# First full raw-Bass version of the audio tower: wavelet tokenizer, linear attention and top-1 expert layer, pipelined over batch pairs on five engines

A Trainium2 kernel in raw Bass, reviewed for correctness before it was run.

## The reference

~~~python
import numpy as np
import jax
import jax.numpy as jnp
def _softmax(x, axis=-1):
    return jax.nn.softmax(x, axis=axis)
def _gelu(x):
    return jax.nn.gelu(x, approximate=True)
def _silu(x):
    return jax.nn.silu(x)
def _sigmoid(x):
    return jax.nn.sigmoid(x)
def _layernorm(x, axis=-1, eps=1e-05):
    m = jnp.mean(x, axis=axis, keepdims=True)
    v = jnp.var(x, axis=axis, keepdims=True)
    return (x - m) / jnp.sqrt(v + eps)
def _scatter_add(tgt, idx, src, axis=0):
    return tgt.at[idx].add(src)
def _segment_sum(src, seg, n):
    return jax.ops.segment_sum(src, seg, n)
kernel_name = 'mk_audio_tower_d1_tok_audfeat1024_r4_bc4ad7'
def setup_inputs(seed: int=0):
    np.random.seed(seed)
    _w = jnp.asarray
    def _rec_inputs():
        import jax
        import jax.numpy as jnp
        _rk = jax.random.key(seed)
        x = 0.00021031 + 1.00007 * jax.random.normal(jax.random.fold_in(_rk, 1), (16, 750, 256), jnp.float32)
        return x
    x = _rec_inputs()
    def _L0_tok_setup():
        import jax, jax.numpy as jnp
        import numpy as np
        DB4_DEC_LO = np.array([-0.010597401784997278, 0.032883011666982945, 0.030841381835986965, -0.18703481171888114, -0.02798376941698385, 0.6308807679295904, 0.7148465705525415, 0.23037781330885523], dtype=np.float64)
        NUM_LEVELS = 2
        def _afb1d_low(y, h0):
            B, D, N = y.shape
            L = h0.shape[0]
            outsize = (N + L - 1) // 2
            p = 2 * (outsize - 1) - N + L
            yp = jnp.pad(y, ((0, 0), (0, 0), (p // 2, p - p // 2)))
            k = jnp.broadcast_to(h0[None, None, :], (D, 1, L))
            return jax.lax.conv_general_dilated(yp, k, window_strides=(2,), padding='VALID', dimension_numbers=('NCH', 'OIH', 'NCH'), feature_group_count=D)
        key = jax.random.key(seed)
        x = jax.random.normal(key, (8, 1024, 256), dtype=jnp.float32)
        h0 = jnp.asarray(DB4_DEC_LO[::-1].copy(), dtype=jnp.float32)
        return {'x': x, 'h0': h0}
    _L0_tok_all = _L0_tok_setup()
    _L0_tok_in = {k: v for k, v in _L0_tok_all.items() if k in ('h0',)}
    del _L0_tok_all
    def _L0_attn_setup():
        import jax, jax.numpy as jnp
        import numpy as np
        NUM_HEADS = 32
        EPS = 1e-15
        key = jax.random.key(seed)
        k1, k2, k3, k4 = jax.random.split(key, 4)
        B, N, C = (8, 1024, 256)
        x = jax.random.normal(k1, (B, N, C), dtype=jnp.float32)
        qkv_weight = jax.random.normal(k2, (3 * C, C), dtype=jnp.float32) * C ** (-0.5)
        proj_weight = jax.random.normal(k3, (C, C), dtype=jnp.float32) * C ** (-0.5)
        proj_bias = jax.random.normal(k4, (C,), dtype=jnp.float32) * 0.01
        return {'x': x, 'qkv_weight': qkv_weight, 'proj_weight': proj_weight, 'proj_bias': proj_bias}
    _L0_attn_all = _L0_attn_setup()
    _L0_attn_in = {k: v for k, v in _L0_attn_all.items() if k in ('qkv_weight', 'proj_weight', 'proj_bias')}
    del _L0_attn_all
    def _L0_ffn_setup():
        import jax, jax.numpy as jnp
        import numpy as np
        B, S, H, E = (2, 2048, 256, 8)
        SCALE = 0.5
        key = jax.random.key(seed)
        k1, k2 = jax.random.split(key)
        x = jax.random.normal(k1, (B, S, H), dtype=jnp.float32)
        gate_w = jax.random.normal(k2, (E, H), dtype=jnp.float32) * 0.02
        coeff = SCALE * (1.0 + 0.05 * jnp.arange(E, dtype=jnp.float32))
        expert_w = coeff[:, None, None] * jnp.eye(H, dtype=jnp.float32)
        return {'x': x, 'gate_w': gate_w, 'expert_w': expert_w}
    _L0_ffn_all = _L0_ffn_setup()
    _L0_ffn_in = {k: v for k, v in _L0_ffn_all.items() if k in ('gate_w', 'expert_w')}
    del _L0_ffn_all
    return {'x': x, 'L0_tok_h0': _L0_tok_in['h0'], 'L0_attn_qkv_weight': _L0_attn_in['qkv_weight'], 'L0_attn_proj_weight': _L0_attn_in['proj_weight'], 'L0_attn_proj_bias': _L0_attn_in['proj_bias'], 'L0_ffn_gate_w': _L0_ffn_in['gate_w'], 'L0_ffn_expert_w': _L0_ffn_in['expert_w']}
def reference(x, L0_tok_h0, L0_attn_qkv_weight, L0_attn_proj_weight, L0_attn_proj_bias, L0_ffn_gate_w, L0_ffn_expert_w):
    import jax
    import jax.numpy as jnp
    def _L0_tok_ref(x, h0):
        import jax, jax.numpy as jnp
        import numpy as np
        DB4_DEC_LO = np.array([-0.010597401784997278, 0.032883011666982945, 0.030841381835986965, -0.18703481171888114, -0.02798376941698385, 0.6308807679295904, 0.7148465705525415, 0.23037781330885523], dtype=np.float64)
        NUM_LEVELS = 2
        def _afb1d_low(y, h0):
            B, D, N = y.shape
            L = h0.shape[0]
            outsize = (N + L - 1) // 2
            p = 2 * (outsize - 1) - N + L
            yp = jnp.pad(y, ((0, 0), (0, 0), (p // 2, p - p // 2)))
            k = jnp.broadcast_to(h0[None, None, :], (D, 1, L))
            return jax.lax.conv_general_dilated(yp, k, window_strides=(2,), padding='VALID', dimension_numbers=('NCH', 'OIH', 'NCH'), feature_group_count=D)
        y = jnp.swapaxes(x, 1, 2)
        for _ in range(NUM_LEVELS):
            y = _afb1d_low(y, h0)
        return jnp.swapaxes(y, 1, 2)
    def _L0_attn_ref(x, qkv_weight, proj_weight, proj_bias):
        import jax, jax.numpy as jnp
        import numpy as np
        NUM_HEADS = 32
        EPS = 1e-15
        B, N, C = x.shape
        H = NUM_HEADS
        D = C // H
        qkv = jax.nn.relu(jnp.einsum('bnc,oc->bno', x, qkv_weight))
        qkv = qkv.reshape(B, N, 3, H, D)
        q, k, v = (qkv[:, :, 0], qkv[:, :, 1], qkv[:, :, 2])
        v_pad = jnp.concatenate([v, jnp.ones((B, N, H, 1), dtype=v.dtype)], axis=-1)
        vk = jnp.einsum('bnhe,bnhd->bhed', v_pad.astype(jnp.float32), k.astype(jnp.float32))
        vk_q = jnp.einsum('bhed,bnhd->bnhe', vk, q.astype(jnp.float32))
        proj_input = (vk_q[..., :D] / (vk_q[..., D:] + EPS)).astype(qkv.dtype)
        proj_input = proj_input.reshape(B, N, C)
        y = jnp.einsum('bnc,oc->bno', proj_input, proj_weight) + proj_bias
        return y
    def _L0_ffn_ref(x, gate_w, expert_w):
        import jax, jax.numpy as jnp
        import numpy as np
        B, S, H, E = (2, 2048, 256, 8)
        SCALE = 0.5
        scores = jnp.einsum('bsh,eh->bse', x, gate_w)
        chosen = jnp.argmax(scores, axis=-1)
        onehot = jax.nn.one_hot(chosen, gate_w.shape[0], dtype=x.dtype)
        expert_out = jnp.einsum('bsh,efh->bsef', x, expert_w)
        return x + jnp.einsum('bsef,bse->bsf', expert_out, onehot)
    h = _L0_tok_ref(x, L0_tok_h0)
    h = h + _L0_attn_ref(_layernorm(h, axis=-1), L0_attn_qkv_weight, L0_attn_proj_weight, L0_attn_proj_bias)
    h = h + _L0_ffn_ref(_layernorm(h, axis=-1), L0_ffn_gate_w, L0_ffn_expert_w)
    return h
_drawn_inputs = setup_inputs
def setup_inputs(seed=0):
    import zlib
    import numpy as np
    out = dict(_drawn_inputs(seed))
    spreads = {}
    factors = {'L0_attn_proj_bias': 6.347, 'L0_ffn_gate_w': 2.9}
    for name, (base, spread) in spreads.items():
        noise = np.random.default_rng([zlib.crc32(name.encode()), seed]).standard_normal(out[name].shape)
        drawn = base * np.exp(spread * noise) if base else spread * noise
        out[name] = jnp.asarray(drawn.astype(out[name].dtype))
    for name, factor in factors.items():
        out[name] = (out[name] * factor).astype(out[name].dtype)
    return out
~~~

## The kernel

A first version; none has passed the check yet.

The kernel runs the whole tower over eight batch pairs. Both wavelet levels are folded into one composite filter applied on TensorE, and attention uses block-diagonal K-V matrices with the denominator as extra columns. The five engine programs overlap the previous, current and next pair in each step, with two SBUF buffers per pair-level tensor and all eight PSUM banks shared by hand. Ordering comes from monotonic semaphores whose wait values are computed from the step index, so the middle steps can run in a hardware loop.

~~~python
from contextlib import ExitStack
import concourse.bass as bass
from concourse import mybir
F32 = mybir.dt.float32
ALU = mybir.AluOpType
ACT = mybir.ActivationFunctionType
AX_X = mybir.AxisListType.X
P = 128
C = 256
KC = C // P
TAPS = 8
GRP = 32
HD = 8
E = 8
EPS = 1e-5
DEN_EPS = 1e-15
def audio_tower(nc, x, h0, wqkvT, wprojT, bias, gateT, wexpT, ident_c, mask_c, tap_c, tie_c, out):
    B, N, _ = x.shape
    NL1 = (N + TAPS - 1) // 2
    NT = (NL1 + TAPS - 1) // 2
    NJ = NT // GRP
    NP = B // 2
    TT = 2 * NT // P
    Q = 2 * NJ
    LEAD = 3 * (TAPS - 2)
    SPAN = 4 * (GRP - 1) + 3 * (TAPS - 1) + 1
    EXTRA = SPAN - P
    FIRST = P - EXTRA
    MID = 2 * (GRP - 1) + TAPS
    NG = C // GRP
    HPG = P // HD
    assert NT % GRP == 0 and (2 * NT) % P == 0 and TT == 3 and FIRST == 4 * GRP - LEAD
    assert FIRST + P * (NJ - 1) == N and NT == 3 * 64
    xp = x.rearrange("(s b) n c -> s n b c", b=2)
    outp = out.rearrange("b t c -> (b t) c").rearrange("(s k p) c -> s p k c", p=P, k=TT)
    with ExitStack() as ctx:
        def sb(name, shape, dt=F32):
            return ctx.enter_context(nc.sbuf_tensor(name, shape, dt))
        def sem(name):
            return ctx.enter_context(nc.semaphore(name))
        def two(name, shape, dt=F32):
            return [sb(f"{name}{i}", shape, dt) for i in range(2)]
        wqkv = sb("wqkv", [P, KC, 3 * C])
        wproj = sb("wproj", [P, KC, C])
        gate = sb("gate", [P, KC, E])
        wexp = sb("wexp", [P, KC, E * C])
        bias_bc = sb("bias_bc", [P, C])
        ident = sb("ident", [P, P])
        mask = sb("mask", [P, P + HPG])
        tie = sb("tie", [P, TT * E])
        taps = sb("taps", [MID, TAPS, 2 * P + GRP])
        h0_bc = sb("h0_bc", [MID, TAPS])
        tap_terms = sb("tap_terms", [MID, TAPS, 2 * P + GRP])
        levels = sb("levels", [MID, 2 * P + GRP])
        filt = sb("filt", [P, 3, GRP])
        eps_t = sb("eps_t", [P, 1])
        xb = two("xb", [P, Q, C])
        h = two("h", [P, TT * C])
        hb = two("hb", [P, TT * C])
        stats1, stats2 = two("stats1_", [P, TT, 6]), two("stats2_", [P, TT, 6])
        mv1, mv2 = two("mv1_", [P, TT, 2]), two("mv2_", [P, TT, 2])
        std1, std2 = two("std1_", [P, TT]), two("std2_", [P, TT])
        rstd1, rstd2 = two("rstd1_", [P, TT]), two("rstd2_", [P, TT])
        xn1 = two("xn1_", [P, TT, C])
        xT = two("xT", [P, KC, TT * P])
        kv = two("kv", [P, 4, 2 * NG, GRP + 1])
        qT = two("qT", [P, KC, TT * P])
        bd = two("bd", [P, 2, KC, P + HPG])
        rden = two("rden", [P, TT, 2 * HPG])
        den = two("den", [P, TT, 2 * HPG])
        att = two("att", [P, TT, C])
        attT = two("attT", [P, KC, TT * P])
        h2 = two("h2_", [P, TT * C])
        xn2 = two("xn2_", [P, TT, C])
        x2T = two("x2T", [P, KC, TT * P])
        acc = two("acc", [P, TT, C])
        score = two("score", [P, TT * E])
        smax = two("smax", [P, TT])
        key = two("key", [P, TT * E])
        kmax = two("kmax", [P, TT])
        onehot = two("onehot", [P, TT * E])
        banks = [ctx.enter_context(nc.psum_tensor(f"bank{i}", [P, 2, 512], F32)) for i in range(2)]
        conv_ps, tr_ps = banks
        conv_flat = conv_ps[:, :, :].rearrange("p a b -> p (a b)")
        b4, b5, b6, b7 = [ctx.enter_context(nc.psum_tensor(f"ps{i}", [P, 512], F32)) for i in range(4, 8)]
        x_loaded = [sem("x_loaded0"), sem("x_loaded1")]
        names = """const_loaded w_loaded stored kv_ones filt_terms filt_levels filt_ps filt_ready
            conv_done h_ready hb_ready stats1_done var1_ready std1_ready rstd1_ready xn1_ready
            t1_done xT_ready kv_done kv_act kv_dve q_done q0_ready q1_ready vk_done bd_ready
            vkq_done den_copied rden_ready att_ready at_done attT_ready proj_done h2_ready
            stats2_done var2_ready std2_ready rstd2_ready xn2_ready t2_done x2T_ready
            score_done score_copied smax_ready eq_ready key_ready kmax_ready onehot_ready
            r_ready ffn_done acc_half ffn_used""".split()
        S = {n: sem(n) for n in names}
        block = ctx.enter_context(nc.Block())
        def run_steps(eng, step):
            step(-1, 1, 1, now=False, prev=False)
            step(0, 0, 1, prev=False)
            step(1, 1, 2)
            step(2, 0, 2)
            with eng.Fori(1, NP // 2 - 1) as i:
                step(i * 2 + 1, 1, i + 2)
                step(i * 2 + 2, 0, i + 2)
            step(NP - 1, 1, 0, nxt=False)
            step(NP, 0, 0, nxt=False, now=False)
        @block.sync
        def _(sp):
            sp.dma_start(taps[:, :, :], tap_c).then_inc(S["const_loaded"], 16)
            sp.dma_start(h0_bc[:, :], h0.rearrange("(a k) -> a k", a=1).to_broadcast([MID, TAPS])).then_inc(S["const_loaded"], 16)
            def load(s, a):
                xs = xp[s]
                sp.dma_start(xb[a][:, 0:Q:NJ, :], xs[0:P, :, :]).then_inc(x_loaded[a], 16)
                for b in range(2):
                    sp.dma_start(xb[a][:, NJ * b + 1:NJ * (b + 1), :],
                                 xs[FIRST:N, b, :].rearrange("(j p) c -> p j c", p=P)).then_inc(x_loaded[a], 16)
            load(0, 0)
            sp.dma_start(ident[:, :], ident_c).then_inc(S["w_loaded"], 16)
            sp.dma_start(mask[:, :], mask_c).then_inc(S["w_loaded"], 16)
            sp.dma_start(tie[:, :], tie_c).then_inc(S["w_loaded"], 16)
            sp.dma_start(bias_bc[:, :], bias.rearrange("(a k) -> a k", a=1).to_broadcast([P, C])).then_inc(S["w_loaded"], 16)
            sp.dma_start(wqkv[:, :, :], wqkvT.rearrange("(k p) o -> p k o", p=P)).then_inc(S["w_loaded"], 16)
            sp.dma_start(wproj[:, :, :], wprojT.rearrange("(k p) o -> p k o", p=P)).then_inc(S["w_loaded"], 16)
            sp.dma_start(gate[:, :, :], gateT.rearrange("(k p) o -> p k o", p=P)).then_inc(S["w_loaded"], 16)
            load(1, 1)
            sp.dma_start(wexp[:, :, :], wexpT.rearrange("(k p) o -> p k o", p=P)).then_inc(S["w_loaded"], 16)
            def step(s, a, now=True, prev=True, nxt=True, more=True):
                if nxt and more:
                    sp.wait_ge(S["conv_done"], s + 2)
                    load(s + 3, 1 - a)
                if prev:
                    sp.wait_ge(S["ffn_used"], 4 * TT * s)
                    sp.dma_start(outp[s - 1], acc[1 - a][:, :, :]).then_inc(S["stored"], 16)
            step(-1, 1, now=False, prev=False)
            step(0, 0, prev=False)
            with sp.Fori(0, NP // 2 - 2) as i:
                step(i * 2 + 1, 1)
                step(i * 2 + 2, 0)
            step(NP - 3, 1, more=False)
            step(NP - 2, 0, more=False)
            step(NP - 1, 1, nxt=False)
            step(NP, 0, nxt=False, now=False)
            sp.wait_ge(S["stored"], 16 * NP)
        @block.gpsimd
        def _(pool):
            for a in range(2):
                nc.gpsimd.memset(kv[a][:, :, :, :], 0.0).then_inc(S["kv_ones"], 1)
            pool.wait_ge(S["kv_ones"], 2)
            for a in range(2):
                nc.gpsimd.memset(kv[a][:, :, NG:, GRP:], 1.0).then_inc(S["kv_ones"], 1)
            pool.wait_ge(S["w_loaded"], 8 * 16)
            def step(s, a, turn, now=True, prev=True, nxt=True):
                if prev:
                    pool.wait_ge(S["xn2_ready"], TT * s)
                    if not (isinstance(s, int) and s < 3):
                        pool.wait_ge(S["stored"], 16 * (s - 2))
                    nc.gpsimd.tensor_tensor(acc[1 - a][:, :, :], h2[1 - a][:, :].rearrange("p (k c) -> p k c", c=C),
                                            xn2[1 - a][:, :, :], ALU.add).then_inc(S["r_ready"], 1)
                if nxt:
                    pool.wait_ge(S["h_ready"], s + 2)
                    if prev:
                        pool.wait_ge(S["h2_ready"], s)
                    for t in range(TT):
                        ins = nc.gpsimd.tensor_tensor(hb[1 - a][:, t * C:(t + 1) * C], h[1 - a][:, t * C:(t + 1) * C],
                                                      bias_bc[:, :], ALU.add)
                    ins.then_inc(S["hb_ready"], 1)
            run_steps(pool, step)
        @block.scalar
        def _(act):
            act.wait_ge(S["filt_ps"], 1)
            nc.scalar.activation(filt[:, :, :], b4[:, 0:3 * GRP].rearrange("p (m o) -> p m o", o=GRP), ACT.Copy).then_inc(S["filt_ready"], 1)
            def step(s, a, turn, now=True, prev=True, nxt=True):
                n = 1 - a
                if now:
                    act.wait_ge(S["kv_ones"], 4)
                    act.wait_ge(S["kv_done"], TT * s + 1)
                    nc.scalar.activation(kv[a][:, 0, :, 0:GRP], b5[:, :].rearrange("p (g c) -> p g c", c=GRP), ACT.Relu).then_inc(S["kv_act"], 1)
                    act.wait_ge(S["kv_done"], TT * s + 3)
                    nc.scalar.activation(kv[a][:, 3, :, 0:GRP], b7[:, :].rearrange("p (g c) -> p g c", c=GRP), ACT.Relu).then_inc(S["kv_act"], 1)
                    act.wait_ge(S["q_done"], KC * s + 2)
                    nc.scalar.activation(qT[a][:, 1, :], b5[:, 0:TT * P], ACT.Relu).then_inc(S["q1_ready"], 1)
                if prev:
                    act.wait_ge(S["var2_ready"], s)
                    nc.scalar.activation(std2[n][:, :], mv2[n][:, :, 1], ACT.Sqrt, bias=eps_t[:, 0:1]).then_inc(S["std2_ready"], 1)
                if nxt:
                    act.wait_ge(S["conv_done"], s + 2)
                    if prev:
                        act.wait_ge(S["hb_ready"], s)
                    nc.scalar.activation(h[n][:, :], conv_flat[:, 0:TT * C], ACT.Copy).then_inc(S["h_ready"], 1)
                    act.wait_ge(S["var1_ready"], s + 2)
                    nc.scalar.activation(std1[n][:, :], mv1[n][:, :, 1], ACT.Sqrt, bias=eps_t[:, 0:1]).then_inc(S["std1_ready"], 1)
                    act.wait_ge(S["t1_done"], s + 2)
                    if prev:
                        act.wait_ge(S["q_done"], KC * s)
                    nc.scalar.activation(xT[n][:, :, :], tr_ps[:, :, 0:TT * P], ACT.Copy).then_inc(S["xT_ready"], 1)
                if prev:
                    act.wait_ge(S["t2_done"], s)
                    nc.scalar.activation(x2T[n][:, :, :], conv_ps[:, :, 0:TT * P], ACT.Copy).then_inc(S["x2T_ready"], 1)
                if now:
                    for m, bank in enumerate((b4, b5)):
                        act.wait_ge(S["at_done"], KC * s + m + 1)
                        nc.scalar.activation(attT[a][:, m, :], bank[:, 0:TT * P], ACT.Copy).then_inc(S["attT_ready"], 1)
            run_steps(act, step)
        @block.vector
        def _(dve):
            nc.vector.memset(eps_t[:, :], EPS)
            dve.wait_ge(S["const_loaded"], 32)
            for k in range(TAPS):
                nc.vector.tensor_scalar(tap_terms[:, k, :], taps[:, k, :], h0_bc[:, k:k + 1], None, ALU.mult).then_inc(S["filt_terms"], 1)
            dve.wait_ge(S["filt_terms"], TAPS)
            nc.vector.tensor_reduce(levels[:, :], tap_terms[:, :, :].rearrange("p k x -> p x k"), AX_X, ALU.add).then_inc(S["filt_levels"], 1)
            dve.wait_ge(S["w_loaded"], 8 * 16)
            def norm(src, dst, st, mv, std, rstd, cnt, stats_done, var_ready, std_ready, rstd_ready, ready):
                for t in range(TT):
                    nc.vector.bn_stats(st[:, t, :], src[:, t * C:(t + 1) * C]).then_inc(S[stats_done], 1)
                for t in range(TT):
                    dve.wait_ge(S[stats_done], TT * cnt - TT + t + 1)
                    ins = nc.vector.bn_aggr(mv[:, t, :], st[:, t, :])
                ins.then_inc(S[var_ready], 1)
                dve.wait_ge(S[std_ready], cnt)
                nc.vector.reciprocal(rstd[:, :], std[:, :]).then_inc(S[rstd_ready], 1)
                dve.wait_ge(S[rstd_ready], cnt)
                for t in range(TT):
                    nc.vector.tensor_scalar(dst[:, t, :], src[:, t * C:(t + 1) * C], mv[:, t, 0:1], rstd[:, t:t + 1],
                                            ALU.subtract, ALU.mult).then_inc(S[ready], 1)
            def step(s, a, turn, now=True, prev=True, nxt=True):
                n = 1 - a
                if now:
                    dve.wait_ge(S["kv_ones"], 4)
                    dve.wait_ge(S["kv_done"], TT * s + 2)
                    nc.vector.tensor_scalar_max(kv[a][0:64, 1, :, 0:GRP], b6[0:64, :].rearrange("p (g c) -> p g c", c=GRP), 0.0)
                    nc.vector.tensor_scalar_max(kv[a][64:P, 2, :, 0:GRP], b6[64:P, :].rearrange("p (g c) -> p g c", c=GRP), 0.0).then_inc(S["kv_dve"], 1)
                    dve.wait_ge(S["q_done"], KC * s + 1)
                    nc.vector.tensor_scalar_max(qT[a][:, 0, :], b4[:, 0:TT * P], 0.0).then_inc(S["q0_ready"], 1)
                if prev:
                    dve.wait_ge(S["proj_done"], s)
                    dve.wait_ge(S["hb_ready"], s)
                    nc.vector.tensor_tensor(h2[n][:, 0:2 * C], b6[:, :], hb[n][:, 0:2 * C], ALU.add)
                    nc.vector.tensor_tensor(h2[n][:, 2 * C:3 * C], b7[:, 0:C], hb[n][:, 2 * C:3 * C], ALU.add).then_inc(S["h2_ready"], 1)
                    dve.wait_ge(S["h2_ready"], s)
                    norm(h2[n], xn2[n], stats2[n], mv2[n], std2[n], rstd2[n], s,
                         "stats2_done", "var2_ready", "std2_ready", "rstd2_ready", "xn2_ready")
                if now:
                    dve.wait_ge(S["vk_done"], s + 1)
                    if prev:
                        dve.wait_ge(S["vkq_done"], TT * s)
                    vk = b4[:, 0:4 * (GRP + 1)].rearrange("p (m e) -> p m e", e=GRP + 1)
                    for b in range(2):
                        for m in range(KC):
                            i = KC * b + m
                            nc.vector.tensor_tensor(bd[a][:, b, m, 0:P].rearrange("p (g e) -> p g e", e=GRP),
                                                    vk[:, i:i + 1, 0:GRP].to_broadcast([P, P // GRP, GRP]),
                                                    mask[:, 0:P].rearrange("p (g e) -> p g e", e=GRP), ALU.mult)
                    for b in range(2):
                        for m in range(KC):
                            i = KC * b + m
                            ins = nc.vector.tensor_scalar(bd[a][:, b, m, P:], mask[:, P:], vk[:, i, GRP:GRP + 1], None, ALU.mult)
                    ins.then_inc(S["bd_ready"], 1)
                if nxt:
                    dve.wait_ge(S["h_ready"], s + 2)
                    norm(h[n], xn1[n], stats1[n], mv1[n], std1[n], rstd1[n], s + 2,
                         "stats1_done", "var1_ready", "std1_ready", "rstd1_ready", "xn1_ready")
                if now:
                    for t, bank in enumerate((b5, b6, b7)):
                        nd = bank[:, 0:KC * (P + HPG)].rearrange("p (m e) -> p m e", e=P + HPG)
                        dve.wait_ge(S["vkq_done"], TT * s + t + 1)
                        nc.vector.tensor_scalar_add(den[a][:, t, :].rearrange("p (m e) -> p m e", e=HPG), nd[:, :, P:], DEN_EPS).then_inc(S["den_copied"], 1)
                        dve.wait_ge(S["den_copied"], TT * s + t + 1)
                        nc.vector.reciprocal(rden[a][:, t, :], den[a][:, t, :]).then_inc(S["rden_ready"], 1)
                        dve.wait_ge(S["rden_ready"], TT * s + t + 1)
                        for m in range(KC):
                            ins = nc.vector.tensor_tensor(
                                att[a][:, t, m * P:(m + 1) * P].rearrange("p (g e) -> p g e", e=HD),
                                nd[:, m, 0:P].rearrange("p (g e) -> p g e", e=HD),
                                rden[a][:, t, m * HPG:(m + 1) * HPG].rearrange("p (g o) -> p g o", o=1).to_broadcast([P, HPG, HD]),
                                ALU.mult)
                        ins.then_inc(S["att_ready"], 1)
                if prev:
                    sc3 = score[n][:, :].rearrange("p (t e) -> p t e", e=E)
                    k3 = key[n][:, :].rearrange("p (t e) -> p t e", e=E)
                    o3 = onehot[n][:, :].rearrange("p (t e) -> p t e", e=E)
                    def spread(v):
                        return v[:, :].rearrange("p (t o) -> p t o", o=1).to_broadcast([P, TT, E])
                    dve.wait_ge(S["score_done"], s)
                    nc.vector.tensor_copy(score[n][:, :], b6[:, 0:TT * E]).then_inc(S["score_copied"], 1)
                    dve.wait_ge(S["score_copied"], s)
                    nc.vector.tensor_reduce(smax[n][:, :], sc3, AX_X, ALU.max).then_inc(S["smax_ready"], 1)
                    dve.wait_ge(S["smax_ready"], s)
                    nc.vector.tensor_tensor(k3, sc3, spread(smax[n]), ALU.is_equal).then_inc(S["eq_ready"], 1)
                    dve.wait_ge(S["eq_ready"], s)
                    nc.vector.tensor_tensor(key[n][:, :], key[n][:, :], tie[:, :], ALU.mult).then_inc(S["key_ready"], 1)
                    dve.wait_ge(S["key_ready"], s)
                    nc.vector.tensor_reduce(kmax[n][:, :], k3, AX_X, ALU.max).then_inc(S["kmax_ready"], 1)
                    dve.wait_ge(S["kmax_ready"], s)
                    nc.vector.tensor_tensor(o3, k3, spread(kmax[n]), ALU.is_equal).then_inc(S["onehot_ready"], 1)
                    dve.wait_ge(S["onehot_ready"], s)
                    dve.wait_ge(S["r_ready"], s)
                    c = 0
                    for t in range(TT):
                        for e2 in range(E // 2):
                            bank = (b6, b7)[c % 2]
                            dve.wait_ge(S["ffn_done"], 4 * TT * (s - 1) + c + 1)
                            for j in range(2):
                                e = 2 * e2 + j
                                ins = nc.vector.scalar_tensor_tensor(
                                    acc[n][:, t, :], bank[:, j * C:(j + 1) * C], onehot[n][:, t * E + e:t * E + e + 1],
                                    acc[n][:, t, :], ALU.mult, ALU.add)
                                if j == 0:
                                    ins.then_inc(S["acc_half"], 1)
                                    dve.wait_ge(S["acc_half"], 4 * TT * (s - 1) + c + 1)
                            ins.then_inc(S["ffn_used"], 1)
                            dve.wait_ge(S["ffn_used"], 4 * TT * (s - 1) + c + 1)
                            c += 1
            run_steps(dve, step)
        @block.tensor
        def _(pe):
            pe.wait_ge(S["filt_levels"], 1)
            second = levels[:, 2 * P:]
            nc.tensor.matmul(b4[:, 0:GRP], levels[:, LEAD:LEAD + P], second, start=True, stop=True)
            nc.tensor.matmul(b4[:, GRP:2 * GRP], levels[:, 0:P], second, start=True, stop=True)
            nc.tensor.matmul(b4[:, 2 * GRP:3 * GRP], levels[:, P:2 * P], second, start=True, stop=True).then_inc(S["filt_ps"], 1)
            pe.wait_ge(S["filt_ready"], 1)
            def conv(a, x_count):
                pe.wait_ge(x_loaded[a], x_count)
                for t in range(TT):
                    for g in range(4):
                        q = 4 * t + g
                        ins = nc.tensor.matmul(conv_flat[GRP * g:GRP * (g + 1), t * C:(t + 1) * C],
                                               filt[:, 0 if q % NJ == 0 else 1, :], xb[a][:, q, :],
                                               start=True, stop=q % NJ in (0, NJ - 1), tile_position=(0, GRP * g))
                    for g in range(4):
                        q = 4 * t + g
                        if q % NJ not in (0, NJ - 1):
                            ins = nc.tensor.matmul(conv_flat[GRP * g:GRP * (g + 1), t * C:(t + 1) * C],
                                                   filt[:, 2, :], xb[a][:, q + 1, :],
                                                   start=False, stop=True, tile_position=(0, GRP * g))
                ins.then_inc(S["conv_done"], 1)
            def flip(dst, src, s_ready, base):
                for t in range(TT):
                    pe.wait_ge(S[s_ready], base + t + 1)
                    for m in range(KC):
                        ins = nc.tensor.transpose(dst(m)[:, t * P:(t + 1) * P], src[:, t, m * P:(m + 1) * P], ident[:, :])
                return ins
            def step(s, a, turn, now=True, prev=True, nxt=True):
                n = 1 - a
                if now:
                    pe.wait_ge(S["xT_ready"], s + 1)
                    if prev:
                        pe.wait_ge(S["attT_ready"], KC * s)
                    for t, bank in enumerate((b5, b6, b7)):
                        if prev and t == 1:
                            pe.wait_ge(S["ffn_used"], 4 * TT * (s - 1))
                        for k in range(KC):
                            ins = nc.tensor.matmul(bank[:, :], xT[a][:, k, t * P:(t + 1) * P], wqkv[:, k, C:],
                                                   start=k == 0, stop=k == KC - 1)
                        ins.then_inc(S["kv_done"], 1)
                    for m, bank in enumerate((b4, b5)):
                        if m == 1:
                            pe.wait_ge(S["kv_act"], 2 * s + 1)
                        for k in range(KC):
                            ins = nc.tensor.matmul(bank[:, 0:TT * P], wqkv[:, k, m * P:(m + 1) * P], xT[a][:, k, :],
                                                   start=k == 0, stop=k == KC - 1)
                        ins.then_inc(S["q_done"], 1)
                if prev:
                    pe.wait_ge(S["attT_ready"], KC * s)
                    if now:
                        pe.wait_ge(S["kv_dve"], s + 1)
                        pe.wait_ge(S["kv_act"], 2 * s + 2)
                    else:
                        pe.wait_ge(S["ffn_used"], 4 * TT * (s - 1))
                    for t in range(TT):
                        o = b6[:, t * C:(t + 1) * C] if t < 2 else b7[:, 0:C]
                        for k in range(KC):
                            ins = nc.tensor.matmul(o, attT[n][:, k, t * P:(t + 1) * P], wproj[:, k, :],
                                                   start=k == 0, stop=k == KC - 1)
                    ins.then_inc(S["proj_done"], 1)
                if nxt:
                    if prev and not (isinstance(s, int) and s < 2):
                        pe.wait_ge(S["x2T_ready"], s - 1)
                    conv(n, 48 * turn)
                if now:
                    pe.wait_ge(S["kv_act"], 2 * s + 2)
                    pe.wait_ge(S["kv_dve"], s + 1)
                    pe.wait_ge(S["q0_ready"], s + 1)
                    for b in range(2):
                        for m in range(KC):
                            i = KC * b + m
                            for k, seg in enumerate(((0, 1), (3, 2))[b]):
                                for g in range(4):
                                    ins = nc.tensor.matmul(b4[GRP * g:GRP * (g + 1), i * (GRP + 1):(i + 1) * (GRP + 1)],
                                                           kv[a][:, seg, 4 * m + g, 0:GRP], kv[a][:, seg, NG + 4 * m + g, :],
                                                           start=k == 0, stop=k == 1, tile_position=(0, GRP * g))
                    ins.then_inc(S["vk_done"], 1)
                if nxt:
                    flip(lambda m: tr_ps[:, m, :], xn1[n], "xn1_ready", TT * (s + 1)).then_inc(S["t1_done"], 1)
                if now:
                    pe.wait_ge(S["bd_ready"], s + 1)
                    pe.wait_ge(S["q1_ready"], s + 1)
                    if prev:
                        pe.wait_ge(S["h2_ready"], s)
                    for t, bank in enumerate((b5, b6, b7)):
                        for m in range(KC):
                            o = bank[:, m * (P + HPG):(m + 1) * (P + HPG)]
                            if t == 1:
                                for b in range(2):
                                    ins = nc.tensor.matmul(o[64 * b:64 * b + 64, :], qT[a][:, m, P + 64 * b:P + 64 * b + 64],
                                                           bd[a][:, b, m, :], start=True, stop=True, tile_position=(0, 64 * b))
                            else:
                                ins = nc.tensor.matmul(o, qT[a][:, m, t * P:(t + 1) * P], bd[a][:, t // 2, m, :],
                                                       start=True, stop=True)
                        ins.then_inc(S["vkq_done"], 1)
                if prev:
                    if nxt:
                        pe.wait_ge(S["h_ready"], s + 2)
                    flip(lambda m: conv_ps[:, m, :], xn2[n], "xn2_ready", TT * (s - 1)).then_inc(S["t2_done"], 1)
                if now:
                    for m, bank in enumerate((b4, b5)):
                        pe.wait_ge(S["att_ready"], TT * s + TT)
                        for t in range(TT):
                            ins = nc.tensor.transpose(bank[:, t * P:(t + 1) * P], att[a][:, t, m * P:(m + 1) * P], ident[:, :])
                        ins.then_inc(S["at_done"], 1)
                if prev:
                    pe.wait_ge(S["x2T_ready"], s)
                    if now:
                        pe.wait_ge(S["att_ready"], TT * s + TT)
                    else:
                        pe.wait_ge(S["h2_ready"], s)
                    for t in range(TT):
                        for k in range(KC):
                            ins = nc.tensor.matmul(b6[:, t * E:(t + 1) * E], x2T[n][:, k, t * P:(t + 1) * P], gate[:, k, :],
                                                   start=k == 0, stop=k == KC - 1)
                    ins.then_inc(S["score_done"], 1)
                    pe.wait_ge(S["score_copied"], s)
                    c = 0
                    for t in range(TT):
                        for e2 in range(E // 2):
                            bank = (b6, b7)[c % 2]
                            if c >= 2:
                                pe.wait_ge(S["ffn_used"], 4 * TT * (s - 1) + c - 1)
                            for k in range(KC):
                                ins = nc.tensor.matmul(bank[:, :], x2T[n][:, k, t * P:(t + 1) * P],
                                                       wexp[:, k, 2 * e2 * C:2 * (e2 + 1) * C], start=k == 0, stop=k == KC - 1)
                            ins.then_inc(S["ffn_done"], 1)
                            c += 1
            pe.wait_ge(S["w_loaded"], 8 * 16)
            run_steps(pe, step)
_INS = ['x', 'L0_tok_h0', 'L0_attn_qkv_weight', 'L0_attn_proj_weight', 'L0_attn_proj_bias', 'L0_ffn_gate_w', 'L0_ffn_expert_w']
_OUTS = [((16, 192, 256), 'float32')]
def kernel(**inputs):
    import numpy as _np
    import concourse.bacc as _bacc
    from concourse import mybir as _mybir
    from concourse.bass_utils import run_bass_kernel_spmd as _run
    put = {
        "x": inputs["x"],
        "h0": inputs["L0_tok_h0"],
        "wqkvT": _np.transpose(inputs["L0_attn_qkv_weight"]),
        "wprojT": _np.transpose(inputs["L0_attn_proj_weight"]),
        "bias": inputs["L0_attn_proj_bias"],
        "gateT": _np.transpose(inputs["L0_ffn_gate_w"]),
        "wexpT": _np.transpose(inputs["L0_ffn_expert_w"], (2, 0, 1)).reshape(C, E * C),
    }
    put["ident_c"] = _np.eye(P, dtype=_np.float32)
    row = _np.arange(P)[:, None]
    put["mask_c"] = _np.concatenate([row // HD == _np.arange(P)[None, :] // HD,
                                     row // HD == _np.arange(P // HD)[None, :]], axis=1).astype(_np.float32)
    mid = _np.arange(2 * (GRP - 1) + TAPS)[:, None, None]
    tap = _np.arange(TAPS)[None, :, None]
    put["tap_c"] = _np.concatenate([_np.arange(2 * P)[None, None, :] - 2 * mid == tap,
                                    mid - 2 * _np.arange(GRP)[None, None, :] == tap], axis=2).astype(_np.float32)
    put["tie_c"] = _np.tile(_np.arange(E, 0, -1, dtype=_np.float32), (P, 3))
    nc = _bacc.Bacc("TRN2", target_bir_lowering=False, num_devices=1)
    arrays, args = {}, []
    for name, a in put.items():
        a = _np.ascontiguousarray(a)
        arrays[f"in_{name}_dram"] = a
        args.append(nc.dram_tensor(f"in_{name}_dram", a.shape, _mybir.dt.from_np(a.dtype), kind="ExternalInput").ap())
    for i, (shape, dtype) in enumerate(_OUTS):
        dt = _mybir.dt.from_np(_np.dtype(dtype))
        args.append(nc.dram_tensor(f"out_{i}_dram", shape, dt, kind="ExternalOutput").ap())
    audio_tower(nc, *args)
    r = _run(nc, [arrays], core_ids=[0])
    return r.results[0]["out_0_dram"]
~~~

## The check

The check is the build for the chip, then a run in the instruction-level simulator with its race detector on. The run must end, and the outputs must be finite and agree with the reference within bounds. The ways it can end:

A. it passes
B. a data race: two accesses to the same memory (SBUF, PSUM or DRAM) that nothing orders, a PSUM bank conflict among them
C. a semaphore race: a wait that different increments can meet, or an increment or clear that is not ordered with a wait and can change what the wait sees
D. deadlock or hang: instructions wait on each other for ever, whether the build finds the cycle, the simulator stops, or the run times out
E. NaN or inf turns up in an output or on the way
F. wrong values: finite, but they differ from the reference by more than the check allows
G. a read of memory that was never written or still holds another tile's data, or an access out of bounds
H. the build refuses the kernel: no space, an operand or instruction that the hardware rules do not allow, or a check of the builder such as low-precision accumulation
I. the chip stops the program with an error

## The review, before the run

**Sizes.** NT=192, NJ=6, TT=3, Q=12, FIRST=110, MID=70. SBUF use is about 163 KB per partition. PSUM use is 2+2+4 = 8 banks. There are 54 named semaphores. All fit.

**Filter.** Output `o` needs x[4o+2j+k-18], and LEAD=18. Chunk j≥1 starts at 128j-18, so 18 rows come from chunk j+1 through `filt[:, 2, :]`. Groups 0 and 5 need one matmul. First-level rows outside 0..377 see only zero padding, so the composite is exact at the borders.

**PSUM accumulation.** Conv and vk groups interleave only across quadrants. Every other group in a bank closes before the next start, so no bits are lost.

**Banks.**
- b4: q is read by DVE (`q0_ready`), then vk is read by DVE, then att transposes follow `att_ready`, then `attT_ready` gates the next step.
- b5: `kv_act` 2s+1 gates q, `q1_ready` gates vkq, `att_ready` gates the transposes.
- b6/b7: `kv_dve` and `kv_act` 2s+2 gate proj, `h2_ready` gates vkq, `att_ready` gates score. `ffn_used` 12(s-1)+c-1 gates ffn reuse, and 12(s-1) gates the next kv.
- conv_ps: conv, `h_ready` s+2, flip2, `x2T_ready`. tr_ps is guarded by `xT_ready` s+1.

No unordered pair was found.

**SBUF reuse.** `h` is guarded by `hb_ready` s, `hb` by `h2_ready` s, and `xT` by `q_done` 2s. `h2` and `xn2` are guarded by `r_ready` and PE order. DVE read-after-write has its own waits, including `acc_half` and `ffn_used`.

**Loads.** Each `x_loaded[a]` receives 48 per load. PE waits for 48, 96, 144, 192. A buffer's next load is issued only after `conv_done`, so every wait needs all outstanding increments. `w_loaded` 128 and `const_loaded` 32 are also full totals.

**Stores: least trusted.** Both `acc` slots share one semaphore: `sp.dma_start(outp[s - 1], acc[1 - a][:, :, :]).then_inc(S["stored"], 16)`. Pool reuses a slot after `pool.wait_ge(S["stored"], 16 * (s - 2))`, which is not a total.

At s=3, Pool waits for 16 so that pair 0's store has finished reading `acc[0]`. Pair 1's store from `acc[1]` is issued once `ffn_used` reaches 24, at the end of DVE step 2. Pool reaches its wait only after `xn2_ready` 9, produced in DVE step 3.

So both stores may be outstanding. SP never waits for the first before issuing the second. `r_ready` for pair 1 skips the stored wait (`s < 3`), and later steps only require the store before that. Either store, or a mix of partial increments, can meet 16.

The Trainium skill's "DMA: Bandwidth & Descriptors" says completion is not FIFO within an issuing engine. It asks for one semaphore per in-flight slot. The loads follow that and the stores do not. The long real-time gap between the stores would keep values right in a timed run, but it is not an ordering. A detector that assumes FIFO per queue would let it through.

**Deadlock.** Traced s=-1 to 8, including `now`, `prev` and `nxt` off. PE, ACT, DVE and Pool waits all point to earlier work, and loads stay two steps ahead. The final `stored` of 128 equals eight stores.

**Numerics and initialisation.** A zero denominator gives 0·1e15 = 0. The tie weights 8..1 pick the first maximum, as argmax does. Segments 1 and 2 keep zero K rows from the memset, so their ones column adds nothing. All of `xb`, `nd`, conv and `acc` is written before it is read. Weight layouts match the einsums.

**Build.** DVE operands have at most one PSUM tensor, Pool touches no PSUM, and matmuls are at most 512 columns in one bank. Positional argument orders and loop-expression arithmetic remain a small risk.

A 27%, B 8%, C 51%, D 2%, E 1%, F 3%, G 2%, H 5%, I 1%

Forecast: C

## The result

The version failed with a semaphore race.

~~~text
SemaphoreRace: Pool (I-199) waits for semaphore $104 stored >= 16, which can be met by SP (I-112) (incremented it to 16) and also by SP (I-140) (incremented it to 32): on hardware the wait may pass after either.
~~~

## The repair

A later version passed the same check. Against the failing version:

~~~diff
--- before.py
+++ after.py
@@ -84,7 +84,8 @@
         conv_flat = conv_ps[:, :, :].rearrange("p a b -> p (a b)")
         b4, b5, b6, b7 = [ctx.enter_context(nc.psum_tensor(f"ps{i}", [P, 512], F32)) for i in range(4, 8)]
         x_loaded = [sem("x_loaded0"), sem("x_loaded1")]
-        names = """const_loaded w_loaded stored kv_ones filt_terms filt_levels filt_ps filt_ready
+        stored = [sem("stored0"), sem("stored1")]
+        names = """const_loaded w_loaded kv_ones filt_terms filt_levels filt_ps filt_ready
             conv_done h_ready hb_ready stats1_done var1_ready std1_ready rstd1_ready xn1_ready
             t1_done xT_ready kv_done kv_act kv_dve q_done q0_ready q1_ready vk_done bd_ready
             vkq_done den_copied rden_ready att_ready at_done attT_ready proj_done h2_ready
@@ -101,8 +102,8 @@
             with eng.Fori(1, NP // 2 - 1) as i:
                 step(i * 2 + 1, 1, i + 2)
                 step(i * 2 + 2, 0, i + 2)
-            step(NP - 1, 1, 0, nxt=False)
-            step(NP, 0, 0, nxt=False, now=False)
+            step(NP - 1, 1, NP // 2 + 1, nxt=False)
+            step(NP, 0, NP // 2 + 1, nxt=False, now=False)
         @block.sync
         def _(sp):
             sp.dma_start(taps[:, :, :], tap_c).then_inc(S["const_loaded"], 16)
@@ -129,7 +130,7 @@
                     load(s + 3, 1 - a)
                 if prev:
                     sp.wait_ge(S["ffn_used"], 4 * TT * s)
-                    sp.dma_start(outp[s - 1], acc[1 - a][:, :, :]).then_inc(S["stored"], 16)
+                    sp.dma_start(outp[s - 1], acc[1 - a][:, :, :]).then_inc(stored[1 - a], 16)
             step(-1, 1, now=False, prev=False)
             step(0, 0, prev=False)
             with sp.Fori(0, NP // 2 - 2) as i:
@@ -139,7 +140,8 @@
             step(NP - 2, 0, more=False)
             step(NP - 1, 1, nxt=False)
             step(NP, 0, nxt=False, now=False)
-            sp.wait_ge(S["stored"], 16 * NP)
+            for a in range(2):
+                sp.wait_ge(stored[a], 16 * NP // 2)
         @block.gpsimd
         def _(pool):
             for a in range(2):
@@ -152,7 +154,7 @@
                 if prev:
                     pool.wait_ge(S["xn2_ready"], TT * s)
                     if not (isinstance(s, int) and s < 3):
-                        pool.wait_ge(S["stored"], 16 * (s - 2))
+                        pool.wait_ge(stored[1 - a], 16 * (turn - 2))
                     nc.gpsimd.tensor_tensor(acc[1 - a][:, :, :], h2[1 - a][:, :].rearrange("p (k c) -> p k c", c=C),
                                             xn2[1 - a][:, :, :], ALU.add).then_inc(S["r_ready"], 1)
                 if nxt:
@@ -212,8 +214,9 @@
             def norm(src, dst, st, mv, std, rstd, cnt, stats_done, var_ready, std_ready, rstd_ready, ready):
                 for t in range(TT):
                     nc.vector.bn_stats(st[:, t, :], src[:, t * C:(t + 1) * C]).then_inc(S[stats_done], 1)
+                dve.wait_ge(S[stats_done], TT * cnt)
+                dve.nop(nofuse=True)
                 for t in range(TT):
-                    dve.wait_ge(S[stats_done], TT * cnt - TT + t + 1)
                     ins = nc.vector.bn_aggr(mv[:, t, :], st[:, t, :])
                 ins.then_inc(S[var_ready], 1)
                 dve.wait_ge(S[std_ready], cnt)
~~~

## Which parts matter

Each of these was run through the same check:

- only the part of the repair at lines 104 to 105 (from `step(NP - 1, 1, 0, nxt=False)`) of the failing version: failed with a semaphore race, as before
- only the part of the repair at lines 215 to 216 (from `for t in range(TT):`) of the failing version: failed with a semaphore race, as before
- the repair without its part at lines 104 to 105 (from `step(NP - 1, 1, 0, nxt=False)`) of the failing version: was refused by the build ("ValueError: I-224: sem-ge-imm wait on semaphore #102 (stored0) compares with -32, which the hardware reads as unsigned 4294967264. A wait value must be between 0 and 2147483647. /   line 484, in kernel: r = _run(nc, [arrays], core_ids=[0])")
- the repair without its part at lines 215 to 216 (from `for t in range(TT):`) of the failing version: passed the check

## Why

**The fault.** SP stores every pair with `sp.dma_start(outp[s - 1], acc[1 - a][:, :, :]).then_inc(S["stored"], 16)`. The two `acc` buffers alternate, but all eight stores count on the one semaphore `stored`. Pool guards the reuse of a buffer with `pool.wait_ge(S["stored"], 16 * (s - 2))`.

**The arithmetic.** Pool skips that wait while `s` is an integer below 3. Its loop `eng.Fori(1, NP // 2 - 1)` starts at i=1, so the first guarded step is s=3. The wait there is for 16, which is the value in the message and occurs at no other step.

At s=3, a=1, Pool writes `acc[0]`. It needs the store of pair 0, issued by SP at s=1 from `acc[0]`.

SP issues the store of pair 1 at s=2, from `acc[1]`, once `ffn_used` reaches 24. It waits for neither store to complete. DVE posts that 24th `ffn_used` at the end of its step 2, and `xn2_ready` 9 only in its step 3. Pool waits for that 9 first.

So both stores can be in flight when Pool stands at its wait. The message names the two: SP I-112, which brought `stored` to 16, and SP I-140, which brought it to 32. Since each store adds 16, these are the first and second stores. A count of 16 may consist of increments from either, or a mix. It does not prove that pair 0 has left `acc[0]`.

**What removes it.** The repair gives each buffer its own semaphore, `stored = [sem("stored0"), sem("stored1")]`. SP increments `stored[1 - a]`, and Pool waits `pool.wait_ge(stored[1 - a], 16 * (turn - 2))`.

At s=3, turn=3, the wait is 16 on `stored[0]`. The next store to raise `stored[0]` is pair 2's at SP step 3. It needs `ffn_used` 36, which needs `r_ready` 3, which Pool posts after this wait. Only pair 0's store can therefore meet it. Steps 5 and 7 ask for 32 and 48 on `stored[0]`; steps 4, 6 and 8 ask for 16, 32 and 48 on `stored[1]`. Each is the full total issued so far for that buffer.

This is a cure, because the value now identifies the store. The final wait becomes 64 on each semaphore, four stores apiece.

**The companion lines.** The last two steps passed `turn` as 0, harmless while `turn` served only `conv(n, 48 * turn)` under `nxt`. Once Pool's wait uses it, 0 gives 16·(0−2) = −32. The repair without lines 104 to 105 was refused by the build with that value on `stored0`. Those lines alone still failed with the semaphore race. They are needed by the new formula but do not remove the race.

**Unrelated lines.** The change in `norm`, a single `stats_done` wait and a `nop`, has no part in this. Alone it failed with a semaphore race, and the repair without it passed.

**Not settled.** Other possible cures, such as SP waiting for the earlier store before it issues the next, were not run. The effect on output values was not shown either.

## On a chip

It could do harm: the Trainium skill's "DMA: Bandwidth & Descriptors" says that two DMAs in flight on one semaphore can fill a count between them, so Pool could overwrite `acc[0]` while pair 0's store still reads it and wrong rows would reach the output. The two stores wait for `ffn_used` 12 and 24, a whole DVE step apart, so a lag that long may be rare; no chip run is shown.

## The review in hindsight

The review was right about the letter and the place. The deciding step was to compare the wait with what could be outstanding: it called `16 * (s - 2)` "not a total", then counted that `ffn_used` 24 comes before `xn2_ready` 9. That gave the value 16 at s=3 and the two stores that the message reports.

The contrast with the loads was also sound: `x_loaded` has one semaphore per buffer, the stores did not.

One sentence is loose. It says the long gap between the stores "would keep values right in a timed run", but no timing was worked out and no run shows it. The hedge that a detector assuming FIFO per queue would let the wait through did not apply here: the checker objected to two stores from the same engine.

## What to carry to other kernels

When double-buffered DMAs share one counting semaphore, check each wait against the total of all increments, finished or in flight, that may have been issued by that point. If the wait value is lower than that total, it does not by itself say which transfer finished; give each buffer its own semaphore, wait for that buffer's full count, and repeat the check on the new semaphores. When a wait formula starts to use a parameter that earlier callers could fill with anything, recompute it at every call, the last steps included: here a placeholder 0 became a wait for −32 and the build refused it.
